# A change to a kernel

A Trainium2 kernel in raw Bass. Each change is traced through the code before it is run; then its result is given, and at the end why.

## The inputs

From the reference program:

~~~python
kernel_name = 'mk_conv_attn_hybrid_d2_conv_nchw256_r4_d4c63b'
~~~

The reference program's inputs, by name, type and shape:

~~~text
x: float32 [4, 64, 16, 16]
L0_conv_proj1_w: float32 [64, 64]
L0_conv_proj1_b: float32 [64]
L0_conv_conv0_w: float32 [64, 1, 5, 5]
L0_conv_conv0_b: float32 [64]
L0_conv_inproj_w: float32 [64, 64]
L0_conv_inproj_b: float32 [64]
L0_conv_dw_w: float32 [64, 1, 3, 3]
L0_conv_dw_b: float32 [64]
L0_conv_ln_g: float32 [64]
L0_conv_ln_b: float32 [64]
L0_conv_off_w: float32 [64, 144]
L0_conv_off_b: float32 [144]
L0_conv_mask_w: float32 [64, 72]
L0_conv_mask_b: float32 [72]
L0_conv_outproj_w: float32 [64, 64]
L0_conv_outproj_b: float32 [64]
L0_conv_conv_w: float32 [64, 64]
L0_conv_conv_b: float32 [64]
L0_conv_proj2_w: float32 [64, 64]
L0_conv_proj2_b: float32 [64]
L1_attn_att_w: float32 [192]
L1_attn_z_w: float32 [64, 128]
L1_attn_z_b: float32 [64]
L1_attn_r_w: float32 [64, 128]
L1_attn_r_b: float32 [64]
L1_attn_f_w: float32 [64, 128]
L1_attn_f_b: float32 [64]
L1_ffn_router_w: float32 [8, 64]
L1_ffn_w1: float32 [8, 64, 64]
L1_ffn_b1: float32 [8, 64]
L1_ffn_w2: float32 [8, 64, 64]
L1_ffn_b2: float32 [8, 64]
~~~

## The kernel

This version passes the check below. Parts that the changes do not touch are left out, as marked.

~~~python
import math
from contextlib import ExitStack
import concourse.bass as bass
from concourse import mybir
ALU = mybir.AluOpType
ACT = mybir.ActivationFunctionType
AX_X = mybir.AxisListType.X
F32 = mybir.dt.float32
BF16 = mybir.dt.bfloat16
I32 = mybir.dt.int32
P = 128
B, C, H, W = 4, 64, 16, 16
BL = 2
BH = B // BL
HW = H * W
N = BL * HW
IT = HW // P
G, GC, K3 = 8, 8, 3
NPT = K3 * K3
XL = 4
XQ = W // XL
XG = XL * G
VW = XL * C
OM = 3 * G * NPT
E = 8
EP = E // 2
# ... lines 27 to 33 left out
TILE = 32
TG = P // TILE
PE5, PE3 = 20, 9
AR = 3
# ... lines 38 to 42 left out
QB = 4
PARTS = 3
FIELDS = [
    ("proj1", P), ("w5", 25), ("w3", 9), ("b_proj1", 1), ("b_conv0", 1), ("b_dw", 1), ("g_ln", 1), ("b_ln", 1),
    ("eps", 1), ("one", 1), ("minus_one", 1), ("b_proj2", 1), ("b_outproj", 1), ("b_conv", 1), ("wb", 1), ("wc", 1),
    ("b_z", 1), ("b_r", 1), ("b_f", 1), ("b1", EP), ("later", 2), ("ident2", C),
    ("ident", P), ("wa", BH), ("center", P), ("mean", P),
    ("inproj", C), ("offmask", OM), ("b_row", C + OM),
    ("outproj_t", P), ("conv", P), ("proj2", P), ("proj2_t", P),
    ("zx", P), ("za", P), ("rx", P), ("ra", P), ("fx", P), ("fa", P),
    ("w1", EP * BH * P), ("w2", EP * C), ("router", BH * E), ("b2", C), ("pick", EP * P), ("rank", E),
    ("base", 2 * NPT * XL), ("grid", W),
]
COL = {}
_at = 0
for _name, _width in FIELDS:
    COL[_name] = (_at, _width)
    _at += _width
NCOL = _at
CUTS = [0, COL["ident"][0], COL["inproj"][0], COL["outproj_t"][0], COL["w1"][0], NCOL]
def conv_attn_moe(nc, A_x, A_w, v_dram, out):
    ctx = ExitStack()
    with ctx:
        def sb(name, shape, dt=F32):
            return ctx.enter_context(nc.sbuf_tensor(name, shape, dt))
        def sem(name):
            return ctx.enter_context(nc.semaphore(name))
        wts = sb("wts", [P, NCOL])
        def w(name, a=0, b=None, p0=0, p1=P):
            at, width = COL[name]
            return wts[p0:p1, at + a:at + (width if b is None else b)]
        def half(bh):
            return bh * 64, bh * 64 + 64
        x_in = sb("x_in", [P, BL, HW])
        ones = sb("ones", [PARTS, 3, P], BF16)
        idle = sb("idle", [P, 512], BF16)
        ident4 = sb("ident4", [P, TILE])
        center4 = sb("center4", [P, 2, C])
        cenh = sb("cenh", [P, P])
        w_oc = sb("w_oc", [P, P])
# ... lines 83 to 95 stand in the diff
        h_dense = sb("h_dense", [P, BL, VWX, H, XQ])
        b_dwc = sb("b_dwc", [P, 1])
        ln_room = sb("ln_room", [P, 4 * BL, HW])
        sq, lnv, rstd, xn = (ln_room[:, i * BL:(i + 1) * BL, :] for i in range(4))
        x1 = sb("x1", [P, BL, HW])
        v_tok = sb("v_tok", [P, BL, CELLS])
        v_win = sb("v_win", [P, BL, K5, CELLS])
        past = sb("past", [P, BL, 2 * NPT * XG])
        minus_ident = sb("minus_ident", [P, P])
        lmax = sb("lmax", [P, BL, XG])
        lsub = sb("lsub", [P, BL, NPT, XG])
        prob = sb("prob", [P, BL, NPT * XG])
        psum_p = sb("psum_p", [P, BL, XG])
        rsum = sb("rsum", [P, BL, XG])
        near_hat = sb("near_hat", [P, BL, NPT * XG])
        o_abs = sb("o_abs", [P, BL, 2 * NPT * XG])
        a5_rows_sb = sb("a5_rows_sb", [P, BL, len(POOLED), K5 * XG])
        over_sum = sb("over_sum", [P, BL])
        far = sb("far", [1, BL], I32)
        ym = sb("ym", [P, BL, K3, NPT * XG])
        terms = sb("terms", [P, BL, K3, K3, NPT * XG])
        diag_room = terms[:, :, :, :, :].rearrange("p b x y c -> p (b x y c)")
        diag5 = diag_room[:, 0:PE5 * TILE].rearrange("p (k n) -> p k n", k=PE5)
        diag3 = diag_room[:, PE5 * TILE:(PE5 + PE3) * TILE].rearrange("p (k n) -> p k n", k=PE3)
        prod = sb("prod", [P, BL, K5, K5, VW])
        tap_room = prod[:, :, :, :, :].rearrange("p b y x c -> p b (y x c)")
        by_tap5 = tap_room[:, :, 0:TG * HW].rearrange("p b (r n) -> p b r n", r=TG)
        by_tap3 = tap_room[:, :, TG * HW:2 * TG * HW].rearrange("p b (r n) -> p b r n", r=TG)
        samp = sb("samp", [P, BL, VW])
        samp_t = sb("samp_t", [P, BL, HW])
        by_slab = ln_room[:, :, :].rearrange("p (b r) n -> p b r n", b=BL)
        zu = sb("zu", [P, BL, HW])
        xb = sb("xb", [P, BL, HW])
        s_pos = sb("s_pos", [P, BL, 2, NPT * XG])
        s_hy = sb("s_hy", [P, NPT * XG])
        s_hx = sb("s_hx", [P, NPT * XG])
        s_min = sb("s_min", [P, NPT * XG])
# ... lines 133 to 163 left out
        rx_ = late(HW)
        fz_ = late(HW)
        gsum = late(HW)
        sq2 = late(HW)
        lnv2 = late(HW)
        rstd2 = late(HW)
        sq3 = late(HW)
        lnv3 = late(HW, place="terms")
        rstd3 = late(HW, place="terms")
        x2 = late(HW, place="terms")
        h_act = prod[:, :, :, :, :].rearrange("p b y x c -> p b (y x c)")[:, :, 0:EP * BH * HW].rearrange(
            "p b (e n) -> p b e n", e=EP)
        h_cmb = late(2, BH * HW)
        res = sb("res", [P, BL, HW])
        smax = sb("smax", [P, BL, IT, BH])
        a_col = sb("a_col", [P, BL, IT, BH])
        a_max = sb("a_max", [P, BL, IT, BH])
        nbias = sb("nbias", [P, BL, IT, BH])
        prsum = sb("prsum", [P, BL, IT, BH])
        prinv = sb("prinv", [P, BL, IT, BH])
        NT = IT * BH
        rmax = sb("rmax", [P, BL, NT])
        rsub = sb("rsub", [P, BL, NT, E])
        r1 = sb("r1", [P, BL, NT, E])
        k1 = sb("k1", [P, BL, NT])
        p1 = sb("p1", [P, BL, NT, E])
        rest = sb("rest", [P, BL, NT, E])
        m2 = sb("m2", [P, BL, NT])
        e2 = sb("e2", [P, BL, NT, E])
        r2 = sb("r2", [P, BL, NT, E])
        k2 = sb("k2", [P, BL, NT])
        p2 = sb("p2", [P, BL, NT, E])
        both = sb("both", [P, BL, NT, E])
        apart = sb("apart", [P, BL, NT, E])
        gap = sb("gap", [P, BL, NT])
        lead = sb("lead", [P, BL, NT])
        tilt = sb("tilt", [P, BL, NT, E])
# ... lines 201 to 208 stand in the diff
        x_loaded = sem("x_loaded")
        pads_zero = sem("pads_zero")
        zeros_set = sem("zeros_set")
        edges_cleared = sem("edges_cleared")
        ones_set = sem("ones_set")
        idle_set = sem("idle_set")
        diag5_set = sem("diag5_set")
        ident4_set = sem("ident4_set")
        center4_cleared = sem("center4_cleared")
        center4_set = sem("center4_set")
        diag3_set = sem("diag3_set")
        cenh_set = sem("cenh_set")
# ... lines 221 to 226 stand in the diff
        acc5_step = sem("acc5_step")
        taps5_done = sem("taps5_done")
        taps3_done = sem("taps3_done")
        out5_act = sem("out5_act")
        out5_dve = sem("out5_dve")
        out3_act = sem("out3_act")
        out3_dve = sem("out3_dve")
        xb_ready = sem("xb_ready")
        conv5_done = sem("conv5_done")
        h_ready = sem("h_ready")
        h_copied = sem("h_copied")
        halo_copied = sem("halo_copied")
        combos_done = sem("combos_done")
        combos_copied = sem("combos_copied")
        d1_done = sem("d1_done")
        v_done = sem("v_done")
        v_copied = sem("v_copied")
        sq1_done = sem("sq1_done")
        var1_done = sem("var1_done")
        ln1_done = sem("ln1_done")
        rstd1_done = sem("rstd1_done")
        xn_done = sem("xn_done")
        x1_done = sem("x1_done")
        off_done = sem("off_done")
        abs_y_done = sem("abs_y_done")
        mask_done = sem("mask_done")
        abs_done = sem("abs_done")
        near_x_done = sem("near_x_done")
        off_saved = [sem("off_x_saved"), sem("off_y_saved")]
        minus_ident_set = sem("minus_ident_set")
        near_term_done = sem("near_term_done")
        lmax_done = sem("lmax_done")
        lsub_done = sem("lsub_done")
        prob_done = sem("prob_done")
        psum_done = sem("psum_done")
        a5_copied = sem("a5_copied")
        pool_prod_done = sem("pool_prod_done")
# ... lines 264 to 327 left out
        combT_done = sem("combT_done")
        combT_copied = sem("combT_copied")
        hid_done = sem("hid_done")
        gelu_done = sem("gelu_done")
        spread_done = sem("spread_done")
        hcmb_done = sem("hcmb_done")
# ... lines 334 to 344 left out
        def edge_rows(bh, dy):
            p0, p1_ = half(bh)
            n = abs(dy - K5 // 2) * XQ
            return (p0, p0 + n) if dy < K5 // 2 else (p1_ - n, p1_)
        def inner_rows(bh, dy):
            p0, p1_ = half(bh)
            n = abs(dy - K5 // 2) * XQ
            return (p0 + n, p1_) if dy < K5 // 2 else (p0, p1_ - n)
        def window(bl, dy):
            row = v_tok[:, bl, 0:VW] if dy == K5 // 2 else v_win[:, bl, dy, 0:VW]
            return bass.AP(row.tensor, row.offset, [list(row.ap[0]), [C, K5], [GC, XG], [1, GC]])
        def tokens(tile, bl, bh, xl):
            p0, p1_ = half(bh)
            return tile[p0:p1_, bl, xl * 64:xl * 64 + 64]
        def row_group(r):
            return r * TILE, r * TILE + TILE
        def tap5_out(r, t):
            o0, o1 = row_group(t)
            return ps[o0:o1, r, :].rearrange("p (b y x) -> p b y x", b=BL, y=H)
        def tap3_out(bl, r, t):
            o0, o1 = row_group(t)
            return grid(ps[o0:o1, QB * (1 - bl) + r, 0:HW])
        def tap5_banks(bl, first, last):
            return ps[:, first:last, bl * HW:(bl + 1) * HW]
        def tap3_banks(bl, first, last):
            at = QB * (1 - bl)
            return ps[:, at + first:at + last, 0:HW]
        def h_ps(bl):
            return ps[:, (QB, 0)[bl], (HW, 0)[bl]:(HW, 0)[bl] + HW]
        def d1_ps(bl):
            return bank(1 - bl, 1)[:, 0:HW]
        def var1_ps(bl):
            return bank(1 - bl, 1)[:, HW:2 * HW]
        def hid_out(bl, ep, bh):
            at = ep % 2 * HW
            return bank(bl, bh)[:, at:at + HW]
        def hid_in(bl, ep):
            at = ep % 2 * HW
            return ps[:, bl * QB:bl * QB + BH, at:at + HW]
# ... lines 384 to 390 stand in the diff
        def slab_pair(bl, half_):
            first = SLAB_BANKS[2 * half_]
            return ps[:, first:first + 2, bl * VW:(bl + 1) * VW]
        def close_ps(bl):
            return bank(bl, 0)[:, 0:VW]
        def turned_ps(bl):
            return bank(bl, 0)[:, HW:2 * HW]
        def om_ps(bl, kind):
            return bank(bl, (3, 2, 1)[kind])[:, 0:NPT * XG]
        def off_ps(bl, axis):
            return om_ps(bl, axis)
        def msk_ps(bl):
            return om_ps(bl, 2)
        def points(ap):
            return ap.rearrange("p (q x g) -> p q x g", x=XL, g=G)
        def a5_rows(bl, first, last):
            i, at = (0, first) if first < AR else (1, first - AR)
            return bank(bl, i)[:, at * K5 * XG:(at + last - first) * K5 * XG].rearrange(
                "p (y x c) -> p y x c", x=K5, c=XG)
        block = ctx.enter_context(nc.Block())
        @block.sync
        def _(sp):
            sp.dma_start(x_in[:, :, :], A_x).then_inc(x_loaded, 16)
            for i in (1, 3):
                sp.dma_start(wts[:, CUTS[i]:CUTS[i + 1]], A_w[:, CUTS[i]:CUTS[i + 1]]).then_inc(w_loaded[i], 16)
            sp.wait_ge(zeros_set, 1)
            for dy in FETCHED:
                for bh in range(BH):
                    e0, e1 = edge_rows(bh, dy)
# ... lines 420 to 425 stand in the diff
                    for bh in range(BH):
                        d0, d1_ = inner_rows(bh, dy)
                        s0 = d0 + (dy - K5 // 2) * XQ
                        sp.dma_start(v_win[d0:d1_, bl, dy, :], v_tok[s0:s0 + d1_ - d0, bl, :]).then_inc(
                            (v_above if dy < K5 // 2 else v_below)[bl], 16)
            for bl in range(BL):
                for bh in range(BH):
                    p0, p1_ = half(bh)
                    inside = v_blocks[BL * bh + bl, :, 2:2 + H, :].rearrange("q y n -> y q n")
                    sp.dma_start(inside, v_tok[p0:p1_, bl, :]).then_inc(v_stored[bl], 16)
            for bl in range(BL):
                sp.wait_ge(v_stored[bl], 16 * BH)
            for bl in range(BL):
                sp.wait_ge(res_done, bl + 1)
                sp.dma_start(out[:, bl * HW:(bl + 1) * HW], res[:, bl, :]).then_inc(out_stored, 16)
            sp.wait_ge(out_stored, 16 * BL)
        @block.gpsimd
        def _(pool):
            g = nc.gpsimd
            g.memset(upad[:, :, :, :], 0.0).then_inc(pads_zero, 1)
            g.memset(ones[:, :, :], 1.0).then_inc(ones_set, 1)
            pool.wait_ge(ones_set, 1)
            g.memset(ones[:, 1, 0:P:XQ], 0.0).then_inc(ones_set, 1)
            g.memset(ones[:, 2, XQ - 1:P:XQ], 0.0).then_inc(ones_set, 1)
            g.memset(h_dense[:, :, :, :, :], 0.0).then_inc(ones_set, 1)
            g.memset(hpad[:, :, :, :], 0.0).then_inc(pads_zero, 1)
            g.memset(zeros[:, :], 0.0).then_inc(zeros_set, 1)
            g.memset(center4[:, :, :], -1.0 / C).then_inc(center4_cleared, 1)
            pool.wait_ge(w_loaded[0], 16)
            pool.wait_ge(w_loaded[1], 16)
            pool.wait_ge(ident4_set, 1)
            g.tensor_tensor(diag3[:, :, :], ident4[:, :].unsqueeze(1).broadcast_to([P, PE3, TILE]),
                            w("w3", 0, PE3).unsqueeze(2).broadcast_to([P, PE3, TILE]), ALU.mult).then_inc(diag3_set, 1)
            pool.wait_ge(center4_cleared, 1)
            blocks = center4[:, :, :].rearrange("p i c -> p (i c)")
            own = bass.AP(blocks.tensor, blocks.offset, [list(blocks.ap[0]), [C + TILE, 2], [1, TILE]])
            g.tensor_scalar(own, ident4[:, :].unsqueeze(1).broadcast_to([P, 2, TILE]), -1.0 / C, None,
                            ALU.add).then_inc(center4_set, 1)
            for i, name in enumerate(("b_r", "b_f")):
                g.tensor_scalar(half_rf[:, i:i + 1], w(name), 0.5, None, ALU.mult).then_inc(half_set, 1)
            g.tensor_scalar(minus_ident[:, :], w("ident"), -1.0, None, ALU.mult).then_inc(minus_ident_set, 1)
            g.tensor_scalar(cenh[:, :], w("center"), 0.5, None, ALU.mult).then_inc(cenh_set, 1)
            g.tensor_scalar(xb[:, :, :], x_in[:, :, :], w("b_proj2"), None, ALU.add).then_inc(xb_ready, 1)
            pool.wait_ge(w_loaded[2], 16)
            left = w("b_row", p1=PARTS)
            for i in range(PARTS - 1):
                if i:
                    pool.wait_ge(b_row_step, 3 * i)
                g.tensor_copy(b_row_part[:, i, :], left).then_inc(b_row_step, 1)
                pool.wait_ge(b_row_step, 3 * i + 1)
                g.tensor_scalar(b_row_rest[:, i, :], b_row_part[:, i, :], w("later", i, i + 1, 0, PARTS), None,
                                ALU.mult).then_inc(b_row_step, 1)
                pool.wait_ge(b_row_step, 3 * i + 2)
                g.tensor_tensor(b_row_rest[:, i, :], b_row_rest[:, i, :], left, ALU.add).then_inc(b_row_step, 1)
                left = b_row_rest[:, i, :]
# ... lines 481 to 488 stand in the diff
                    pool.wait_ge(b2_step, 2 * i)
                g.tensor_copy(b2_parts[:, i, :], left).then_inc(b2_step, 1)
                if i < PARTS - 1:
                    pool.wait_ge(b2_step, 2 * i + 1)
                    g.tensor_tensor(b2_rest[:, i, :], left, b2_parts[:, i, :], ALU.subtract).then_inc(b2_step, 1)
                    left = b2_rest[:, i, :]
            pool.wait_ge(ones_set, 4)
            for bl in range(BL):
                pool.wait_ge(h_ready, bl + 1)
                rows = hpad[:, bl, 1:1 + H, 1:1 + W].rearrange("p y (q x) -> p x y q", x=XL)
                g.tensor_copy(h_dense[:, bl, 0:2, :, 1:XQ], rows[:, 2:4, :, 0:XQ - 1]).then_inc(halo_copied, 1)
                g.tensor_copy(h_dense[:, bl, 2 + XL:VWX, :, 0:XQ - 1], rows[:, 0:2, :, 1:XQ]).then_inc(halo_copied, 1)
            def products(bl, dy):
                pool.wait_ge(v_below[bl], 16 * BH * len(POOLED))
                pool.wait_ge(a5_copied, bl + 1)
                win = window(bl, dy)
                weights = a5_rows_sb[:, bl, dy - AR, :].rearrange("p (d x) -> p d x", d=K5)
                g.tensor_tensor(prod[:, bl, dy, :, :].rearrange("p d (x c) -> p d x c", c=GC), win,
                                weights.unsqueeze(3).broadcast_to([P, K5, XG, GC]),
                                ALU.mult).then_inc(pool_prod_done, 1)
            def near_terms(bl):
                pool.wait_ge(ym_done, K3 * (bl + 1))
                pool.wait_ge(near_x_done, bl + 1)
                g.tensor_tensor(terms[:, bl, 1, :, :], ym[:, bl, :, :],
                                near_hat[:, bl, :].unsqueeze(1).broadcast_to([P, K3, NPT * XG]),
                                ALU.mult).then_inc(near_term_done, 1)
            near_terms(0)
            near_terms(1)
            for bl in range(BL):
                for dy in POOLED:
                    products(bl, dy)
            for bl in range(BL):
                pool.wait_ge(far_set, bl + 1)
                is_far = pool.value_load(far[0:1, bl:bl + 1], min_val=0, max_val=1)
                with pool.If(is_far > 0):
                    pool.wait_ge(samp_done, bl + 1)
                    pool.wait_ge(v_stored[bl], 16 * BH)
# ... lines 526 to 534 left out
                    def hats(dst, axis, coordinate):
                        at = wts[:, bass.ds(g0 + coordinate, 1)].broadcast_to([P, NPT * XG])
                        g.tensor_tensor(dst, s_pos[:, bl, axis, :], at, ALU.subtract)
# ... lines 538 to 546 left out
                    with pool.Fori(0, H) as y:
                        for bh in range(BH):
                            p0, p1_ = half(bh)
                            row = v_blocks[BL * bh + bl].rearrange("q r n -> r q n")[bass.ds(y + 2, 1), :,
                                                                                     2 * C:2 * C + VW]
                            pool.dma_start(s_v[p0:p1_, :].rearrange("p (q n) -> p q n", q=XQ),
# ... lines 553 to 579 left out
            for bl in range(BL):
                pool.wait_ge(x2_done, bl + 1)
                pool.wait_ge(t2_done, bl + 1)
                pool.wait_ge(combT_copied, BL)
                g.tensor_tensor(base_out[:, bl, :], t2[:, bl, :], x2[:, bl, :], ALU.add).then_inc(base_done, 1)
        @block.scalar
        def _(act):
# ... lines 587 to 608 left out
            a.activation(router_c[:, :], bank(1, 3)[:, HW + P:HW + P + BH * E], ACT.Copy)
# ... lines 610 to 675 left out
            def softmax_exp(bl):
                act.wait_ge(nbias_done, bl + 1)
                for bh in range(BH):
                    for it in range(IT):
                        a.activation(pr[:, bl, bh * IT + it, :], bank(bl, bh)[:, it * HW:(it + 1) * HW], ACT.Exp,
                                     bias=nbias[:, bl, it, bh:bh + 1],
                                     accum_out=prsum[:, bl, it, bh:bh + 1]).then_inc(exp_done, 1)
# ... lines 683 to 734 left out
            for n in range(EP * BL):
                ep, bl = expert(n)
                act.wait_ge(hid_done, n // 2 + 1)
                a.activation(h_act[:, bl, ep, :].rearrange("p (b n) -> p b n", b=BH), hid_in(bl, ep), ACT.Gelu,
                             bias=w("b1", ep, ep + 1)).then_inc(gelu_done, 1)
        @block.vector
        def _(dve):
# ... lines 742 to 744 left out
            v.tensor_tensor(ident4[:, :], w("ident2", 0, TILE), w("ident2", TILE, C), ALU.add).then_inc(ident4_set, 1)
            dve.wait_ge(ident4_set, 1)
            v.tensor_tensor(diag5[:, :, :], ident4[:, :].unsqueeze(1).broadcast_to([P, PE5, TILE]),
                            w("w5", 0, PE5).unsqueeze(2).broadcast_to([P, PE5, TILE]), ALU.mult).then_inc(diag5_set, 1)
            def taps(bl, first, side, acc, padded, weights, bias, step):
                for n, k in enumerate(range(first, side * side)):
# ... lines 751 to 754 left out
                    else:
                        dve.wait_ge(step, bl * (side * side - first) + n)
# ... lines 757 to 877 left out
            def inverse_rows(bl):
                for bh in range(BH):
# ... lines 880 to 882 left out
                    for it in range(IT):
                        v.tensor_scalar(pr[:, bl, bh * IT + it, :], pr[:, bl, bh * IT + it, :],
                                        prinv[:, bl, it, bh:bh + 1], None, ALU.mult).then_inc(norm_done, 1)
# ... lines 886 to 952 left out
            def over_e(t, bl):
                return t[:, bl, :].unsqueeze(2).broadcast_to([P, NT, E])
            def logits(bl):
                return bank(bl, 2)[:, 0:NT * E].rearrange("p (t e) -> p t e", e=E)
            def rstd_tok(bl):
                return bank(bl, 2)[:, NT * E:NT * E + NT]
            steps = [0]
            rank = w("rank").unsqueeze(1).broadcast_to([P, NT, E])
            routed(lambda b: v.tensor_reduce(rmax[:, b, :], logits(b), AX_X, ALU.max), route_done)
            for bl in range(BL):
                dve.wait_ge(route_step[bl], 1)
                v.tensor_tensor(rsub[:, bl, :, :], logits(bl), over_e(rmax, bl), ALU.subtract).then_inc(rsub_done, 1)
            routed(lambda b: v.scalar_tensor_tensor(out=r1[:, b, :, :], in0=rsub[:, b, :, :], scalar=0.0, in1=rank,
                                                    op0=ALU.is_equal, op1=ALU.mult), rsub_done)
            routed(lambda b: v.tensor_reduce(k1[:, b, :], r1[:, b, :, :], AX_X, ALU.max))
            routed(lambda b: v.tensor_tensor(p1[:, b, :, :], rank, over_e(k1, b), ALU.is_equal))
            routed(lambda b: v.scalar_tensor_tensor(out=rest[:, b, :, :], in0=p1[:, b, :, :], scalar=-1e30,
                                                    in1=rsub[:, b, :, :], op0=ALU.mult, op1=ALU.add))
            routed(lambda b: v.tensor_reduce(m2[:, b, :], rest[:, b, :, :], AX_X, ALU.max))
            routed(lambda b: v.tensor_tensor(e2[:, b, :, :], rest[:, b, :, :], over_e(m2, b), ALU.is_equal))
            routed(lambda b: v.tensor_tensor(r2[:, b, :, :], e2[:, b, :, :], rank, ALU.mult))
            routed(lambda b: v.tensor_reduce(k2[:, b, :], r2[:, b, :, :], AX_X, ALU.max))
            routed(lambda b: v.tensor_tensor(p2[:, b, :, :], rank, over_e(k2, b), ALU.is_equal))
            routed(lambda b: v.tensor_tensor(both[:, b, :, :], p1[:, b, :, :], p2[:, b, :, :], ALU.add))
            routed(lambda b: v.tensor_tensor(apart[:, b, :, :], p1[:, b, :, :], p2[:, b, :, :], ALU.subtract))
            for bl in range(BL):
                normed3(bl)
                dve.wait_ge(rstd_turned, bl + 1)
                v.tensor_tensor(gap[:, bl, :], m2[:, bl, :], rstd_tok(bl), ALU.mult).then_inc(gap_done, 1)
            routed(lambda b: v.scalar_tensor_tensor(out=tilt[:, b, :, :], in0=apart[:, b, :, :], scalar=0.5,
                                                    in1=over_e(lead, b), op0=ALU.mult, op1=ALU.mult), lead_done)
            routed(lambda b: v.scalar_tensor_tensor(out=comb[:, b, :, :], in0=both[:, b, :, :], scalar=0.5,
                                                    in1=tilt[:, b, :, :], op0=ALU.mult, op1=ALU.add))
            routed(lambda b: v.tensor_copy(cparts[:, b, :, 0, :], comb[:, b, :, :]))
            routed(lambda b: v.tensor_tensor(crest[:, b, :, :], comb[:, b, :, :], cparts[:, b, :, 0, :],
                                             ALU.subtract))
            routed(lambda b: v.tensor_copy(cparts[:, b, :, 1, :], crest[:, b, :, :]))
            for bl in range(BL):
                dve.wait_ge(route_step[bl], steps[0])
                v.tensor_tensor(cparts[:, bl, :, 2, :], crest[:, bl, :, :], cparts[:, bl, :, 1, :],
                                ALU.subtract).then_inc(comb_done, 1)
# ... lines 994 to 1000 stand in the diff
                dve.wait_ge(spread_done, n + 1)
                if n >= 4:
                    dve.wait_ge(y_done, n - 3)
                v.tensor_tensor(h_cmb[:, bl, ep % 2, :], h_act[:, bl, ep, :], spread_bank(n),
                                ALU.mult).then_inc(hcmb_done, 1)
            for bl in range(BL):
                dve.wait_ge(base_done, bl + 1)
                dve.wait_ge(y_done, 2 * EP - 2 + 2 * bl)
                v.tensor_tensor(res[:, bl, :], bank(bl, 3)[:, 0:HW], base_out[:, bl, :], ALU.add).then_inc(res_done, 1)
        @block.tensor
        def _(pe):
            def mm(out_, lhsT, rhs, start=True, stop=True):
                return nc.tensor.matmul(out_, lhsT, rhs, start=start, stop=stop, skip_group_check=True)
            def keep_warm(n, into):
                for _ in range(n):
                    mm(into, idle[:, 0:P], idle[:, :])
            pe.wait_ge(idle_set, 1)
            keep_warm(WARM["projection"], bank(1, 3))
            pe.wait_ge(x_loaded, 16)
            pe.wait_ge(w_loaded[0], 16)
            for bl in range(BL):
                mm(bank(bl, 0)[:, 0:HW], w("proj1"), x_in[:, bl, :]).then_inc(proj1_done, 1)
            keep_warm(WARM["conv5"], bank(1, 3))
            def conv5():
                for step in range(PE5 // TG):
                    for r in range(TG):
                        p0, p1_ = row_group(r)
                        for t in range(TG):
                            k = step * TG + t
                            last = mm(tap5_out(r, t), diag5[p0:p1_, k, :],
                                      upad[p0:p1_, :, k // K5:k // K5 + H, k % K5:k % K5 + W],
                                      step == 0, step == PE5 // TG - 1)
                last.then_inc(taps5_done, 1)
            def sum_taps5(bl):
                pe.wait_ge(out5_act, bl + 1)
                pe.wait_ge(out5_dve, bl + 1)
                for r in range(TG):
                    o0, o1 = row_group(r)
                    last = mm(h_ps(bl)[o0:o1, :], ident4[:, :], by_tap5[:, bl, r, :])
                last.then_inc(conv5_done, 1)
            def conv3(bl):
                pe.wait_ge(h_ready, bl + 1)
                for first in range(0, PE3, TG):
                    for r in range(TG):
                        p0, p1_ = row_group(r)
                        for k in range(first, min(first + TG, PE3)):
                            last = mm(tap3_out(bl, r, k % TG), diag3[p0:p1_, k, :],
                                      hpad[p0:p1_, bl, k // K3:k // K3 + H, k % K3:k % K3 + W],
                                      k < TG, k >= PE3 - TG)
                last.then_inc(taps3_done, 1)
            def sum_taps3(bl):
# ... lines 1052 to 1054 left out
                for part in range(2):
                    for bh in range(BH):
                        o0, o1 = half(bh)
                        last = mm(d1_ps(bl)[o0:o1, :].rearrange("p (x n) -> p n x", x=XL), center4[:, part, :],
# ... lines 1059 to 1061 left out
            def combos():
# ... lines 1063 to 1068 left out
                mm(bank(1, 3)[:, HW + P:HW + P + BH * E], w("center"), w("router"))
# ... lines 1070 to 1073 left out
            def values(bl):
                pe.wait_ge(h_copied, bl + 1)
                pe.wait_ge(halo_copied, 2 * bl + 2)
                for part, (e0, e1) in enumerate(((2, 2 + XL), (0, 2), (2 + XL, VWX))):
                    mm(bank(bl, 0)[:, e0 * C:e1 * C].rearrange("p (x c) -> p x c", c=C), ones[:, part, :],
                       b_row[:, 0:C].unsqueeze(1).broadcast_to([PARTS, e1 - e0, C]), part == 0, False)
                for e in range(VWX):
                    for bh in range(BH):
                        p0, p1_ = half(bh)
                        last = mm(bank(bl, 0)[p0:p1_, e * C:(e + 1) * C],
                                  h_dense[p0:p1_, bl, e, :, :].rearrange("p y q -> p (y q)"),
                                  w("inproj", p0=p0, p1=p1_), False, True)
                last.then_inc(v_done, 1)
            def bias_rows(bl, kinds):
                for kind in kinds:
                    rows = b_row[:, C + kind * NPT * G:C + (kind + 1) * NPT * G].rearrange("p (q g) -> p q g", g=G)
                    mm(om_ps(bl, kind).rearrange("p (q x g) -> p q x g", x=XL, g=G), ones[:, 0, :],
                       rows.unsqueeze(2).broadcast_to([PARTS, NPT, XL, G]), True, False)
            def offsets(bl):
                pe.wait_ge(x1_done, bl + 1)
                for kind in (2, 1, 0):
                    for xl in range(XL):
                        for bh in range(BH):
                            p0, p1_ = half(bh)
                            into = om_ps(bl, kind).rearrange("p (q x g) -> p q x g", x=XL, g=G)[p0:p1_, :, xl, :]
                            last = mm(into, tokens(x1, bl, bh, xl),
                                      w("offmask", kind * NPT * G, (kind + 1) * NPT * G, p0, p1_), False, True)
# ... lines 1101 to 1117 left out
            pe.wait_ge(b_row_step, 3 * PARTS - 2)
# ... lines 1119 to 1155 left out
            def slab_tiles(at):
                dy = ROWS[at]
# ... lines 1158 to 1161 left out
                for dx in range(K5):
                    n = at * K5 + dx
                    o0, o1 = row_group(n % TG)
                    for r in range(TG):
                        p0, p1_ = row_group(r)
                        last = mm(slab_out(r)[o0:o1, :, :], ident4[p0:p1_, :], prod[p0:p1_, :, dy, dx, :],
                                  n < TG, n >= K5 * K5 - TG)
                if at == K5 - 1:
                    last.then_inc(slabs_done, 1)
            def window_sum():
# ... lines 1172 to 1174 left out
                for at in range(K5):
                    slab_tiles(at)
            def sum_slabs(bl):
# ... lines 1178 to 1180 left out
                for r in range(TG):
                    o0, o1 = row_group(r)
                    last = mm(close_ps(bl)[o0:o1, :], ident4[:, :], by_slab[:, bl, r, :])
# ... lines 1184 to 1188 left out
            def to_channels(bl):
                pe.wait_ge(samp_done, bl + 1)
                pe.wait_ge(slow_done, bl + 1)
                for xl in range(XL):
                    for bh in range(BH):
                        p0, p1_ = half(bh)
                        last = mm(turned_ps(bl)[p0:p1_, xl * 64:xl * 64 + 64], samp[p0:p1_, bl, xl * C:(xl + 1) * C],
                                  w("ident2", p0=p0, p1=p1_))
# ... lines 1197 to 1207 left out
            def scores(bl, it):
                if it == 0:
                    pe.wait_ge(q_done, bl + 1)
                    pe.wait_ge(t0_copied, bl + 1)
                for m in range(2):
                    for bh in range(BH):
                        p0, p1_ = half(bh)
                        o0, o1 = half(m)
                        c0 = it * P + m * 64
                        last = mm(bank(bl, bh)[o0:o1, it * HW:(it + 1) * HW], q[p0:p1_, bl, c0:c0 + 64],
                                  xh[p0:p1_, bl, :])
                if it == IT - 1:
                    last.then_inc(scores_done, 1)
            def token_major(bl):
                pe.wait_ge(xh_done, bl + 1)
                at = COL["ident"][0]
                for it in range(IT):
                    last = mm(bank(bl, 2)[:, it * HW:it * HW + P + BH], xh[:, bl, it * P:(it + 1) * P],
                              wts[:, at:at + P + BH])
                last.then_inc(xtok_done, 1)
            def turn(bl):
                for bh in range(BH):
                    pe.wait_ge(norm_done, BH * IT * bl + IT * (bh + 1))
                    for it in range(IT):
                        for jt in range(IT):
                            c0 = jt * HW + it * P
                            last = nc.tensor.transpose(bank(bl, bh)[:, c0:c0 + P],
                                                       pr[:, bl, bh * IT + it, jt * P:(jt + 1) * P], w("ident"))
                    last.then_inc(pT_done, 1)
            def attend(bl):
                pe.wait_ge(pT_copied_act, bl + 1)
                pe.wait_ge(pT_copied_dve, bl + 1)
                for jt in range(IT):
                    for bh in range(BH):
                        p0, p1_ = half(bh)
                        last = mm(bank(bl, 2)[p0:p1_, HW:2 * HW], xh_tok[:, bl, jt, p0:p1_],
# ... lines 1244 to 1280 left out
            variance(1, sq2, sq2_done, var2_done)
            scores(0, 0)
            scores(0, 1)
            token_major(0)
            scores(1, 0)
            scores(1, 1)
            token_major(1)
            for bl in range(BL):
                gates_x(bl)
            for bl in range(BL):
                turn(bl)
            for bl in range(BL):
                attend(bl)
            for bl in range(BL):
                gates(bl)
            def route(bl):
                pe.wait_ge(t2_done, bl + 1)
                for it in range(IT):
                    last = mm(bank(bl, 2)[:, it * BH * E:(it + 1) * BH * E], t2[:, bl, it * P:(it + 1) * P],
                              router_c[:, :])
                last.then_inc(route_done, 1)
            def turn_rstd(bl):
                pe.wait_ge(rstd3_done, bl + 1)
                pe.wait_ge(rsub_done, bl + 1)
                for it in range(IT):
                    at = NT * E + it * BH
                    last = mm(bank(bl, 2)[:, at:at + BH], rstd3[:, bl, it * P:(it + 1) * P], w("ident")[:, 0:P:C])
                last.then_inc(rstd_turned, 1)
            def hidden(pair, bl):
                if pair == 0:
                    pe.wait_ge(x2_done, bl + 1)
                else:
                    pe.wait_ge(gelu_done, 2 * bl + 2)
                for ep in (2 * pair, 2 * pair + 1):
                    for bh in range(BH):
                        p0, p1_ = half(bh)
                        at = (ep * BH + bh) * P
                        last = mm(hid_out(bl, ep, bh), w("w1", at, at + P, p0, p1_), x2[p0:p1_, bl, :])
# ... lines 1319 to 1349 stand in the diff
                for bh in range(BH):
                    p0, p1_ = half(bh)
                    last = mm(bank(bl, 3)[p0:p1_, 0:HW], w("w2", ep * C, (ep + 1) * C),
                              h_cmb[:, bl, ep % 2, bh * HW:(bh + 1) * HW], False, ep == EP - 1)
                last.then_inc(y_done, 1)
            for bl in range(BL):
                centre3(bl)
                route(bl)
            for bl in range(BL):
                variance(bl, sq3, sq3_done, var3_done)
            keep_warm(WARM["route"], bank(0, 3))
            for bl in range(BL):
                turn_rstd(bl)
            hidden(0, 0)
            hidden(0, 1)
# ... lines 1365 to 1385 stand in the diff
    import numpy as np
    def both(a):
        return np.concatenate([a, a], 0)
    def diag(a):
        out = np.zeros((P, P), np.float32)
        out[:C, :C] = a
        out[C:, C:] = a
        return out
    def sides(a):
        out = np.zeros((2, C, 2, a.shape[1]), np.float32)
        out[0, :, 0] = a
        out[1, :, 1] = a
        return out.reshape(P, -1)
    def top(a):
        out = np.zeros((P, a.shape[1]), np.float32)
        out[:a.shape[0]] = a
        return out
    g = {k: np.asarray(a) for k, a in i.items()}
    L0, L1, FF = "L0_conv_", "L1_attn_", "L1_ffn_"
    f = {}
    f["proj1"] = diag(g[L0 + "proj1_w"])
    f["w5"] = both(g[L0 + "conv0_w"].reshape(C, 25))
    f["w3"] = both(g[L0 + "dw_w"].reshape(C, 9))
    for name, key in (("b_proj1", "proj1_b"), ("b_conv0", "conv0_b"), ("b_dw", "dw_b"), ("g_ln", "ln_g"),
                      ("b_ln", "ln_b"), ("b_proj2", "proj2_b"), ("b_outproj", "outproj_b"), ("b_conv", "conv_b")):
        f[name] = both(g[L0 + key][:, None])
    f["eps"] = np.full((P, 1), 1e-5, np.float32)
    f["one"] = np.ones((P, 1), np.float32)
    f["minus_one"] = -np.ones((P, 1), np.float32)
    for n, name in ((1, "wb"), (2, "wc")):
        f[name] = both(g[L1 + "att_w"][n * C:(n + 1) * C, None])
    f["wa"] = sides(g[L1 + "att_w"][:C, None])
    for gate in "zrf":
        f["b_" + gate] = both(g[L1 + gate + "_b"][:, None])
        f[gate + "x"] = diag(g[L1 + gate + "_w"][:, :C].T)
        f[gate + "a"] = diag(g[L1 + gate + "_w"][:, C:].T)
    rows = np.arange(P)[:, None]
    f["later"] = -(rows > np.arange(2)).astype(np.float32)
    f["b1"] = g[FF + "b1"].reshape(EP, P).T
# ... lines 1425 to 1435 left out
    f["b_row"] = top(np.tile(b_row, (PARTS, 1)))
# ... lines 1437 to 1440 left out
    w1 = np.zeros((BH, C, EP, BH, 2, C), np.float32)
    for bh in range(BH):
        w1[bh, :, :, bh] = g[FF + "w1"].reshape(EP, 2, C, C).transpose(2, 0, 1, 3)
    f["w1"] = w1.reshape(P, -1)
    f["w2"] = g[FF + "w2"].reshape(EP, P, C).transpose(1, 0, 2).reshape(P, EP * C)
    f["router"] = sides(g[FF + "router_w"].T)
    f["b2"] = top(np.tile(g[FF + "b2"], (PARTS, 1)))
    pick = np.zeros((P, EP, 2, C), np.float32)
    for e in range(E):
        pick[e:PARTS * E:E, e // 2, e % 2] = 1.0
    f["pick"] = pick.reshape(P, EP * P)
# ... lines 1452 to 1455 left out
    f["rank"] = np.tile(E - np.arange(E, dtype=np.float32), (P, 1))
# ... lines 1457 to 1479 left out
~~~

## The check

Each version is built for the chip and then run in the instruction-level simulator with its race detector on. The run must end, and the outputs must be finite and agree with the reference within bounds. A version can fail by a data race, a semaphore race, a deadlock, NaN or inf, wrong values, a read of memory that it has not written, or a refusal by the build. The simulator fills memory that was never written with NaN and refuses most reads of bytes that still belong to an earlier tile. The race detector takes semaphore waits and drains, with what follows from them, as order. Queue order serves between TensorE's matmuls and transposes, except in the row-tile case below; on another engine it does not order a compute instruction's write after an earlier compute instruction's read, whatever the distance. It also counts as data races, when nothing orders them, two engines on one PSUM bank and 32-partition quadrant, reads included; two matmuls from different row tiles of one tiling mode into one bank and quadrant; and two Pool instructions in which different Q7 cores both read or both write the same 16 partitions, the cores being counted from each operand's start partition. A wait on an engine's compute instruction covers its earlier compute instructions. Most reads of SBUF or PSUM bytes last written under another tensor's name are refused, padding included.

## Change 1, to the kernel above

~~~diff
--- before.py
+++ after.py
@@ -83,13 +83,14 @@
         b_oc = sb("b_oc", [P, 1])
         w2c = sb("w2c", [P, P])
         half_rf = sb("half_rf", [P, 2])
-        pick_b = sb("pick_b", [PARTS * E, EP * P], BF16)
+        pick_b = sb("pick_b", [2 * TILE, EP * P], BF16)
         ident_b = sb("ident_b", [P, P], BF16)
         b_row = sb("b_row", [PARTS, C + OM], BF16)
         b_row_rest = sb("b_row_rest", [PARTS, 2, C + OM])
         b_row_part = sb("b_row_part", [PARTS, 2, C + OM], BF16)
         b2_parts = sb("b2_parts", [PARTS * E, PARTS, C], BF16)
         b2_rest = sb("b2_rest", [PARTS * E, 2, C])
+        b2_stack = sb("b2_stack", [PARTS * TILE, C], BF16)
         upad = sb("upad", [P, BL, UP, UP])
         acc5 = sb("acc5", [P, BL, HW])
         hpad = sb("hpad", [P, BL, HP, HP])
@@ -201,8 +202,8 @@
         router_c = sb("router_c", [P, BH * E])
         comb = sb("comb", [P, BL, NT, E])
         crest = sb("crest", [P, BL, NT, E])
-        cparts = sb("cparts", [P, BL, NT, PARTS, E], BF16)
-        comb_t = sb("comb_t", [PARTS * E, BL, BH * HW], BF16)
+        cparts = sb("cparts", [P, BL, NT, TILE // E, E], BF16)
+        comb_t = sb("comb_t", [PARTS * TILE, BL, BH * HW], BF16)
         ps = ctx.enter_context(nc.psum_tensor("ps", [P, BL * QB, 512], F32))
         def bank(bl, i):
             return ps[:, bl * QB + i, :]
@@ -221,6 +222,8 @@
         half_set = sem("half_set")
         pick_set = sem("pick_set")
         b2_step = sem("b2_step")
+        pads_cleared = sem("pads_cleared")
+        experts_copied = sem("experts_copied")
         b_row_step = sem("b_row_step")
         proj1_done = sem("proj1_done")
         u_ready = sem("u_ready")
@@ -384,7 +387,7 @@
         def expert(n):
             return n // 4 * 2 + n % 2, n // 2 % BL
         def spread_bank(n):
-            return bank(n % 2, 2) if n // 2 != 2 else bank(0, n % 2)
+            return bank(n % 2, 2) if n // 2 % 2 == 0 else bank(0, n % 2)
         SLAB_BANKS = (2, 3, 6, 7)
         def slab_out(r):
             return ps[:, SLAB_BANKS[r], :].rearrange("p (b n) -> p b n", b=BL)
@@ -420,6 +423,12 @@
                     sp.dma_start(v_win[e0:e1, :, dy, :], zeros[0:e1 - e0, :].rearrange("p (b n) -> p b n", b=BL)
                                  ).then_inc(edges_cleared, 16)
             sp.wait_ge(edges_cleared, len(FETCHED) * BH * 16)
+            sp.wait_ge(pick_set, 1)
+            sp.dma_start(pick_b[TILE:TILE + PARTS * E, :], pick_b[0:PARTS * E, :]).then_inc(experts_copied, 16)
+            sp.wait_ge(pads_cleared, 1)
+            sp.wait_ge(b2_step, 2 * PARTS - 1)
+            for i in range(PARTS):
+                sp.dma_start(b2_stack[i * TILE:i * TILE + PARTS * E, :], b2_parts[:, i, :]).then_inc(experts_copied, 16)
             for bl in range(BL):
                 sp.wait_ge(v_copied, bl + 1)
                 for dy in FETCHED:
@@ -481,8 +490,10 @@
             pool.wait_ge(b_row_step, 3 * PARTS - 3)
             g.tensor_copy(b_row[:, :], left).then_inc(b_row_step, 1)
             pool.wait_ge(w_loaded[4], 16)
-            g.tensor_copy(pick_b[:, :], w("pick", p1=PARTS * E)).then_inc(pick_set, 1)
+            g.tensor_copy(pick_b[0:PARTS * E, :], w("pick", p1=PARTS * E)).then_inc(pick_set, 1)
             g.tensor_copy(ident_b[:, :], w("ident")).then_inc(pick_set, 1)
+            g.memset(b2_stack[:, :], 0.0).then_inc(pads_cleared, 1)
+            g.memset(cparts[:, :, :, PARTS, :], 0.0).then_inc(pads_cleared, 1)
             left = w("b2", p1=PARTS * E)
             for i in range(PARTS):
                 if i:
@@ -994,7 +1005,7 @@
             for bl in range(BL):
                 dve.wait_ge(combT_done, bl + 1)
                 v.tensor_copy(comb_t[:, bl, :],
-                              bank(bl, 2).bitcast(BF16)[0:PARTS * E, 0:BH * HW]).then_inc(combT_copied, 1)
+                              bank(bl, 2).bitcast(BF16)[0:PARTS * TILE, 0:BH * HW]).then_inc(combT_copied, 1)
             for n in range(EP * BL):
                 ep, bl = expert(n)
                 dve.wait_ge(gelu_done, n + 1)
@@ -1319,31 +1330,37 @@
                 last.then_inc(hid_done, 1)
             def turn_comb(bl):
                 pe.wait_ge(pick_set, 2)
+                pe.wait_ge(pads_cleared, 2)
                 pe.wait_ge(comb_done, bl + 1)
                 turned = bank(bl, 2).bitcast(BF16)
                 for bh in range(BH):
                     for it in range(IT):
                         c0 = bh * HW + it * P
-                        last = nc.tensor.transpose(
-                            turned[0:PARTS * E, c0:c0 + P],
-                            cparts[:, bl, it * BH + bh, :, :].rearrange("p a e -> p (a e)"), ident_b[:, :])
+                        for r in range(PARTS):
+                            o0, o1 = row_group(r)
+                            last = nc.tensor.transpose(
+                                turned[o0:o1, c0:c0 + P],
+                                cparts[:, bl, it * BH + bh, :, :].rearrange("p a e -> p (a e)"), ident_b[:, :])
                 last.then_inc(combT_done, 1)
             def bias2(bl):
-                pe.wait_ge(b2_step, 2 * PARTS - 1)
-                for i in range(PARTS):
-                    for bh in range(BH):
-                        p0, p1_ = half(bh)
-                        mm(bank(bl, 3)[p0:p1_, 0:HW], b2_parts[:, i, :], comb_t[:, bl, bh * HW:(bh + 1) * HW],
-                           i == 0, False)
-            def spread(n):
-                ep, bl = expert(n)
-                if n < 2:
-                    pe.wait_ge(combT_copied, n + 1)
-                elif n // 2 == 2:
+                pe.wait_ge(experts_copied, 16 * (PARTS + 1))
+                pe.wait_ge(combT_copied, bl + 1)
+                for bh in range(BH):
+                    p0, p1_ = half(bh)
+                    mm(bank(bl, 3)[p0:p1_, 0:HW], b2_stack[:, :], comb_t[:, bl, bh * HW:(bh + 1) * HW], True, False)
+            def spread_pair(first):
+                if first == 0:
+                    pe.wait_ge(combT_copied, 1)
+                elif first == 2:
+                    pe.wait_ge(combT_copied, 2)
                     pe.wait_ge(gelu_done, 6)
                 else:
-                    pe.wait_ge(hcmb_done, (n - 1, n - 3)[n // 6])
-                mm(spread_bank(n), pick_b[:, ep * P:(ep + 1) * P], comb_t[:, bl, :]).then_inc(spread_done, 1)
+                    pe.wait_ge(hcmb_done, first - 2)
+                for n in (first, first + 1):
+                    ep, bl = expert(n)
+                    at = n % 2 * TILE
+                    mm(spread_bank(n), pick_b[at:at + PARTS * E, ep * P:(ep + 1) * P],
+                       comb_t[at:at + PARTS * E, bl, :]).then_inc(spread_done, 1)
             def second(n):
                 ep, bl = expert(n)
                 pe.wait_ge(hcmb_done, n + 1)
@@ -1365,21 +1382,17 @@
             for bl in range(BL):
                 turn_comb(bl)
             hidden(1, 0)
-            spread(0)
-            spread(1)
+            spread_pair(0)
+            for bl in range(BL):
+                bias2(bl)
             hidden(1, 1)
-            for bl in range(BL):
-                bias2(bl)
-            spread(2)
+            spread_pair(2)
             second(0)
-            spread(3)
             second(1)
-            spread(4)
-            spread(5)
+            spread_pair(4)
             second(2)
             second(3)
-            spread(6)
-            spread(7)
+            spread_pair(6)
             for n in range(4, 2 * EP):
                 second(n)
 def _packed(i):
~~~

### Trace

1. The hunks in order.
- Buffers: `pick_b` grows from 24 to 64 partitions. `b2_stack` [96, 64] BF16 is new. `cparts` gets 4 blocks of 8 instead of 3. `comb_t` grows from 24 to 96 partitions.
- Semaphores: `pads_cleared` and `experts_copied` are new.
- `spread_bank(n)`: n = 0, 1, 4, 5 use `bank(n % 2, 2)`; n = 2, 3, 6, 7 use `bank(0, n % 2)`.
- SP: after the edge DMAs, one DMA copies `pick_b[0:24]` to `pick_b[32:56]`, and three fill `b2_stack`.
- Pool: the pick copy is sliced to 24 rows. Two memsets are added, on `b2_stack` and on block 3 of `cparts`.
- DVE: the `comb_t` copy takes 96 partitions.
- PE: `turn_comb` writes three column groups. `bias2` becomes one matmul per half. `spread_pair` replaces `spread`, and the calls are reordered.

2. Layout of `comb_t`. The transposed view `"p a e -> p (a e)"` has 4*8 = 32 columns, so each transpose writes partitions 32r..32r+31 for r = 0, 1, 2, all inside 0:96. Count per row is 128 slots of two bytes, even and unit step, which the Trainium skill's PSUM page gives as landing each element at its own address. All three have K = 128, hence one row tile, in different quadrants. Rows 24..31 of each group come from block 3, zeroed by the memset, and `pe.wait_ge(pads_cleared, 2)` orders that memset before the transpose. DVE writes only blocks 0..2 of `cparts`, so those bytes do not meet the Pool memset.

3. Arithmetic of `bias2`. Row 32i + 8a + e of `b2_stack` holds part i of b2[e]; the same row of `comb_t` holds part a of the weight. The K = 96 sum covers all nine i, a products, as the three matmuls did. The pad rows are zero on both sides. Start is True once per half, and the halves are different quadrants. Later `second` matmuls accumulate. The values agree.

4. Is `b2_stack` ready? The memset gives `pads_cleared` 1 first, and SP waits for 1. `b2_step` goes copy 1, subtract 2, copy 3, subtract 4, copy 5; SP waits 2*3-1 = 5, so all three parts exist. `bias2` waits `experts_copied` 16*4 = 64, the full total of the four DMAs, so no partial count can satisfy it.

5. Could SP's new waits hang? `pick_set` and `b2_step` come from Pool lines before `pool.wait_ge(ones_set, 4)` and the halo copies. Their printed prerequisites are weight loads, `ident4_set` and Pool's own steps, none of them a product of SP's later v_win DMAs. SP's own weight loads i = 1, 3 were issued earlier. The loads of parts 0, 2 and 4 are in unprinted lines. No cycle appears.

6. Gelu and hidden order. `hidden(1, 0)` waits `gelu_done` 2, `hidden(1, 1)` waits 4. `spread_pair(2)` waits `gelu_done` 6, meaning both reads of banks (0,0) and (0,1) for ep 2, 3 at bl 0 are over; it then writes exactly those banks. `hid_done` 3 precedes it. This part is ordered and can progress.

7. `spread_pair(0)`, by hand. The branch is `if first == 0: pe.wait_ge(combT_copied, 1)`. Then n = 0: ep 0, bl 0, at 0, writes `bank(0, 2)`. n = 1: ep 1, bl 0, at 32, writes `bank(1, 2)`. Which accesses still use `bank(1, 2)`? `turn_comb(1)` has just put the bl = 1 transposes there, and DVE's second `v.tensor_copy(comb_t[:, bl, :], bank(bl, 2)...)` reads them, announcing itself with `combT_copied` 2. The wait for 1 covers only the bl = 0 copy. The old `spread(1)` waited n+1 = 2; that wait is gone.

8. Does anything else order it? PE between `turn_comb(1)` and `spread(1)` runs `hidden(1, 0)`, waiting `gelu_done` 2, which depends on `hid_done` and ACT, not on the second DVE copy. `bias2(1)` waits `combT_copied` 2, but after `spread_pair(0)`. So a PE write and a DVE read of one bank and the same quadrants are unordered, and it is the same data. The Trainium skill's PSUM page names a TensorE write against a VectorE read of one bank and quadrant as a collision. This is a race by the detector's rule.

9. The n = 1 matmul also reads `pick_b[32:56, ...]`. Its writer is the SP DMA, signalled by `experts_copied`. The first PE wait on that semaphore is in `bias2(0)`, issued after `spread_pair(0)`. `turn_comb` waits only `pick_set`, `pads_cleared` and `comb_done`. Could `comb_done` carry the DMA's completion? SP never waits `experts_copied`, and its later DMAs have their own semaphores; the Trainium skill's DMA page says that one queue does not order completions. So this read also has no order after its write. The DMA is issued long before, so its bytes are likely present and a never-written read is improbable.

10. Remaining pairs. `spread_pair(4)` waits `hcmb_done` 2, so banks (0,2) and (1,2) are consumed. `spread_pair(6)` waits 4, so (0,0) and (0,1) are consumed. Row tiles 0 and 32 always go to separate banks within a pair. `h_cmb` for n = 4 waits `y_done` 1 from `second(0)`, already issued, so no hang. Operands start at partitions 0 and 32 with K = 24, on both sides alike, which is legal.

11. Weighing: layout, sums and progress hold. Two orders are missing on every schedule: the DMA into `pick_b[32:56]` against the n = 1 matmul, and DVE's bl = 1 copy out of `bank(1, 2)` against the same matmul's write. Both are data races, and wrong values would only be their consequence. The forecast is that the race detector stops the run at `spread_pair(0)`.

Verdict before the run: it fails with a data race (chance of passing: 3 in 100).

### Result

The version failed with a data race.

~~~text
PsumBankConflict: PSUM bank conflict (core 0): PE WRITE(ps) and the earlier DVE READ(ps) both use PSUM bank 6, partitions 0-31, and nothing orders them: the earlier instruction is DVE instruction #139 and engine PE is only synchronized with DVE instructions through #138.
Prior Instruction I-881 : DVE TensorCopy wait:S[combT_done]>=2 out=[dt.bfloat16@comb_t_set+512:[[1024, 96], [1, 512]]] in=[dt.bfloat16@ps_set+6144:[[8192, 96], [1, 512]]]  update:S[combT_copied]++1
Current Instruction I-1602 :  PE Matmult out=[dt.float32@ps_set+3072:[[4096, 128], [1, 512]]] in=[dt.bfloat16@comb_t_set+32768:[[1024, 24], [1, 512]], dt.bfloat16@pick_b_set+16512:[[512, 24], [1, 128]]] start_tensor_calc=True stop_tensor_calc=True tile_size=(32, 128) tile_position=(32, 0)  update:S[spread_done]++1
~~~

## Trying a fix

Steps 7 and 8 found this: bank 6 is `bank(1, 2)`, DVE #139 (I-881) is the bl = 1 copy raising `combT_copied` to 2, and PE I-1602 is the n = 1 spread. The repair waits for 2, and for `experts_copied` 64, which cures step 9's same slip.

~~~diff
--- before.py
+++ after.py
@@ -1351,5 +1351,6 @@
             def spread_pair(first):
                 if first == 0:
-                    pe.wait_ge(combT_copied, 1)
+                    pe.wait_ge(combT_copied, 2)
+                    pe.wait_ge(experts_copied, 16 * (PARTS + 1))
                 elif first == 2:
                     pe.wait_ge(combT_copied, 2)
~~~

Both DVE copies then precede the first spread, and all four DMAs precede the read of `pick_b[32:56]`. Both counts are full totals, and `bias2` already needed them without any help from `spread_pair(0)`, so no new cycle arises. The remaining risk is a second fault behind the stop, such as a bank or row-tile pair in the later spreads; those orders hold in the printed lines, so a pass is likely. Chance of passing: 90 in 100.

The patched version passed the check.

The run confirms the `combT_copied` wait, not on a chip. That wait cures the reported race. "which cures step 9's same slip" is likely false: the `pick_b` read was probably ordered already. Both waits also hold n = 0, which needs only count 1, so its overlap with DVE's second copy is given up. A wait before n = 1 inside the loop would do.

## Why change 1 failed

The old `spread(1)` was protected by `pe.wait_ge(combT_copied, n + 1)`, that is 2. The wait for 2 in the branch `elif first == 2` does not help, since it comes later.

The deciding rule, one bank and 32-partition quadrant used by two engines without order, is in the check and in the Trainium skill's PSUM page. That page reports error 1004 and wrong data on trn2 when such accesses overlap, so a chip can be harmed.

The trace in hindsight. The forecast was right, and steps 7 and 8 decided it.

Step 9, "this read also has no order after its write", is likely false. The `pick_b` DMA spans 24 partitions, so k = 12, engines 0 to 11. The later v_win inner DMAs span 60 or 56, k = 15 or 14. Pool waits in `products` for the full count of those that raise `v_below`, and each strongly ordered increment follows that engine's earlier writes. The link from Pool to PE rests on left-out lines. Step 11, "Two orders are missing on every schedule" and "Both are data races", likely fails with it. The pass of the patched version does not settle the point, since it adds an `experts_copied` wait before the read.

To carry over. When per-item waits are merged into one wait for a pair, check for each item's output bank which earlier reader's count the old wait demanded; before calling a DMA unordered, check whether full-count waits on later DMAs of the same queue cover its engines.
